# A change to a kernel

A Trainium2 kernel in raw Bass. Each change is traced through the code before it is run; then its result is given, and at the end why.

## The inputs

The reference program's inputs, by name, type and shape:

~~~text
L0_attn_x: float32 [4, 1024, 128]
L0_attn_Wq: float32 [128, 1024]
L0_attn_bq: float32 [1024]
L0_attn_Wk: float32 [128, 1024]
L0_attn_bk: float32 [1024]
L0_attn_Wv: float32 [128, 1024]
L0_attn_bv: float32 [1024]
L0_attn_Wo: float32 [1024, 128]
L0_attn_bo: float32 [128]
L0_ffn_gate_w: float32 [8, 128]
L0_ffn_expert_bias: float32 [8]
L0_ffn_w_up: float32 [8, 512, 128]
L0_ffn_w_down: float32 [8, 128, 512]
~~~

## The kernel

This version passes the check below. Parts that the changes do not touch are left out, as marked.

~~~python
from contextlib import ExitStack
import numpy as np
import concourse.bass as bass
# ... lines 4 to 17 stand in the diff
H, DH = 16, 64
HD = H * DH
NHP = HD // P
VZ = DH + 1
# ... lines 22 to 24 left out
F32, F16, BF16 = mybir.dt.float32, mybir.dt.float16, mybir.dt.bfloat16
I32, U32 = mybir.dt.int32, mybir.dt.uint32
ALU = mybir.AluOpType
ACT = mybir.ActivationFunctionType
AX_X = mybir.AxisListType.X
# ... lines 30 to 33 left out
FEATURE = 2.0 ** -14
BIAS_ONE = 2.0 ** 11
XSCALE = 4096.0
W_UP, W_DOWN, W_QKV, W_OUT = range(4)
def constants():
# ... lines 39 to 41 left out
    trig_rows = np.concatenate([np.tile(cos, (DH, 1)), np.tile(sin, (DH, 1))], 0)
    trig_cols = np.stack([cos.reshape(-1, P).T, sin.reshape(-1, P).T], 1).astype(f)
    trig_cols = np.repeat(trig_cols[:, :, :, None], 2, 3)
# ... lines 45 to 51 stand in the diff
        "c_trig_rows": trig_rows,
# ... lines 53 to 56 left out
        "c_rank": np.tile(np.arange(E, 0, -1, dtype=f), (P, 1)),
# ... lines 58 to 62 left out
def build(nc, d):
    with ExitStack() as ctx:
        def sb(name, shape, dt=F32):
            return ctx.enter_context(nc.sbuf_tensor(name, shape, dt))
# ... lines 67 to 69 left out
        xnh = sb("xnh", [P, NTILE, D])
# ... lines 71 to 88 left out
        rank = sb("rank", [P, E])
# ... lines 90 to 105 left out
        logits = sb("logits", [P, NTILE, E])
        gw = sb("gw", [P, NTILE, E])
# ... lines 108 to 133 stand in the diff
        var4 = sb("var4", [P, TPB])
# ... lines 135 to 144 left out
        xn_new = sb("xn_new", [P, TPB, D])
# ... lines 146 to 149 left out
        def carve(arena):
            at = [0]
            def take(n, dt=F32):
                words = n * mybir.dt.size(dt) // 4
                view = arena[:, at[0]:at[0] + words]
                at[0] += words
                assert at[0] <= arena.shape[1], at[0]
                return view if dt == F32 else view.bitcast(dt)
            return take
        take = carve(arena_c)
        h32 = [take(PAIR * BLK) for _ in range(2)]
        h_hi = [take(PAIR * BLK, F16) for _ in range(4)]
# ... lines 162 to 168 stand in the diff
        take = carve(arena_b)
        xs_in = [take(2 * 2 * D, F16).rearrange("p (s f) -> p s f", s=2) for _ in range(3)]
        xs_T = [take(2 * 2 * P, F16) for _ in range(2)]
        y_sb = [take(2 * D).rearrange("p (s f) -> p s f", s=2) for _ in range(3)]
        yg = [take(TPB * 2 * D).rearrange("p (t s f) -> p t s f", t=TPB, s=2) for _ in range(2)]
        take = carve(arena_a)
# ... lines 175 to 178 left out
        take = carve(arena_b)
# ... lines 180 to 183 left out
        take = carve(arena_c)
# ... lines 185 to 193 left out
        bank = [ctx.enter_context(nc.psum_tensor(f"bank{i}", [P, 2, BLK], F32)) for i in range(4)]
# ... lines 195 to 198 left out
        ps_tr = bank[3][:, 1, :]
# ... lines 200 to 209 left out
        const_ready = sem("const_ready")
        first_stats, first_mean, first_var, first_rstd, first_norm, first_tr, first_hi = (
            sem(f"first_{n}") for n in "stats mean var rstd norm tr hi".split())
# ... lines 213 to 220 left out
        gate_mm, gate_read = sem("gate_mm"), sem("gate_read")
        gate_step, gate_exp, gate_in = sem("gate_step"), sem("gate_exp"), sem("gate_in")
        mask_ready, route_mm, route_step, route_read, route_done = (
            sem(n) for n in "mask_ready route_mm route_step route_read route_done".split())
        xhl_hi, xhl_lo = sem("xhl_hi"), sem("xhl_lo")
        xs_zero = [sem("xs_zero0"), sem("xs_zero1")]
        scat = [sem("scat0"), sem("scat1")]
        in_xs = [sem(f"in_xs{i}") for i in range(3)]
        out_ys = [sem(f"out_ys{i}") for i in range(3)]
# ... lines 230 to 249 left out
        HALF = NTILE // 2
        TPI = 8
        def first_ln_stats(v, half):
            v.wait_ge(in_x[half], 16)
# ... lines 254 to 256 left out
            v.wait_ge(first_stats, half + 1)
# ... lines 258 to 260 left out
            v.wait_ge(first_mean, half + 1)
# ... lines 262 to 264 left out
        def first_ln_power(g, half):
            g.wait_ge(first_var, half + 1)
# ... lines 267 to 269 left out
        def first_ln_apply(v, half):
            v.wait_ge(first_rstd, half + 1)
            with v.Fori(half * HALF // TPI, (half + 1) * HALF // TPI) as i:
                for t in range(TPI):
# ... lines 274 to 278 left out
                    if t % TPB == TPB - 1:
                        op.then_inc(first_norm, 1)
        def first_transpose(pe):
            pe.wait_ge(in_const, 16 * len(small))
            for n in range(NBLK):
                pe.wait_ge(first_norm, n + 1)
# ... lines 285 to 293 left out
        def first_copy(act):
            for n in range(NBLK):
                act.wait_ge(first_tr, n + 1)
                nc.scalar.activation(first_xT32[n], ps_first[n], ACT.Copy, scale=XSCALE).then_inc(first_hi, 1)
        def first_logits(v):
            for n in range(NBLK):
                v.wait_ge(gate_mm, n + 1)
                read_logits(v, n, ps_first[n], 2.0 / XSCALE)
        def read_logits(v, n, ps, scale=2.0):
# ... lines 303 to 313 stand in the diff
            for t in range(TPB):
# ... lines 315 to 321 left out
            nc.vector.tensor_scalar(var4[:], mv[:, :, 1], LN_EPS, 4.0, ALU.add, ALU.mult).then_inc(ln_var, 1)
        def ln_power(g, r, n):
            g.wait_ge(ln_var, turn(r, n) + 1)
            nc.gpsimd.tensor_tensor(rstdh[:], var4[:], minus_half[:, 0:TPB], ALU.pow).then_inc(ln_rstd, 1)
# ... lines 326 to 337 left out
        def ln_copy(act, r, n):
# ... lines 339 to 343 left out
                    act.wait_ge(ln_lo, n_was + 2)
# ... lines 345 to 352 stand in the diff
        def ln_low(v, n):
            v.wait_ge(ln_hi, turn(0, n) + 2)
# ... lines 355 to 364 stand in the diff
            for t in range(TPB):
                i = nc.tensor.matmul(ps_tr[:, t * E:(t + 1) * E], xT32[:, t * P:(t + 1) * P], gate_sb[:],
                                     start=True, stop=True)
            i.then_inc(gate_mm, 1)
        def gate_logits(v, r, n):
            v.wait_ge(gate_mm, r * NBLK + n + 1)
            read_logits(v, n, ps_tr)
        GATE_BEFORE = (0, 1, 3, 5, 7, 9, 11, 13, 15, 17)
# ... lines 373 to 381 stand in the diff
                step[0] += 1
                v.wait_ge(gate_step, step[0])
# ... lines 384 to 392 stand in the diff
                v.wait_ge(gate_exp, i + 1)
                then(nc.vector.tensor_reduce(col(0), gw_, AX_X, ALU.add))
                then(nc.vector.reciprocal(col(1), col(0)))
# ... lines 396 to 413 left out
            elif j == 8:
                then(nc.vector.scalar_tensor_tensor(col(5), col(2), GATE_EPS, col(4), ALU.add, ALU.add))
                then(nc.vector.reciprocal(col(5), col(5)))
            else:
                then(nc.vector.scalar_tensor_tensor(w12[:, 0, tiles], col(2), s_y[:, 0:1], col(5), ALU.mult, ALU.mult))
# ... lines 419 to 491 stand in the diff
            for t in tiles:
# ... lines 493 to 521 stand in the diff
            nc.gpsimd.tensor_tensor(frstdh[:], fvar4[:], minus_half[:, 0:TPB], ALU.pow).then_inc(f["fin_rstd"], 1)
        def combine(v, q):
# ... lines 524 to 545 left out
            nc.vector.tensor_scalar(fvar4[:], fmv[:, :, 1], LN_EPS, 4.0, ALU.add, ALU.mult).then_inc(f["fin_var"], 1)
        def finish_apply(v, q):
            tiles = slice((q % 8) * TPB, (q % 8 + 1) * TPB)
            v.wait_ge(f["fin_rstd"], q + 1)
            for t in range(TPB):
                i = nc.vector.tensor_scalar(zt[:, t, :], zt[:, t, :], fmv[:, t, 0:1], frstdh[:, t:t + 1],
# ... lines 552 to 562 stand in the diff
                if G:
                    pe.wait_ge(f["x_copied"], G)
                for part in range(2):
                    for s in range(2):
                        at = (2 * part + s) * P
                        i = nc.tensor.transpose(ps_x[:, at:at + P], xs_in[G % 3][:, s, part * D:(part + 1) * D], ident_h[:])
                i.then_inc(f["x_tr"], 1)
            def expert_at(packs, p):
                at = ((packs[p // 8] >> (3 * (p % 8))) & 7) * I
# ... lines 572 to 584 left out
            def down(G, at_e):
                pe.wait_ge(f["lo_done"], G + 1)
                if G > 1:
                    pe.wait_ge(f["y_used"], G - 1)
# ... lines 589 to 598 left out
            if k == 0:
                route_product(pe, 0)
                route_product(pe, 1)
                pe.wait_ge(w_dn_ready, 1)
            else:
# ... lines 604 to 621 stand in the diff
                    if k and i % 2 == 0:
# ... lines 623 to 626 left out
                        if p == 10:
                            pe.wait_ge(gate_read, 2 * NBLK)
# ... lines 629 to 637 stand in the diff
                        nc.scalar.activation(h32[G % 2], ps_pre[G % 2][:, :, :].rearrange("p c t -> p (c t)"), ACT.Gelu,
                                             scale=s_pre[:, 0:1]).then_inc(f["gelu_done"], 1)
                        act.wait_ge(f["gelu_done"], G + 1)
                        if G > 3:
# ... lines 642 to 648 stand in the diff
                            ln_copy(act, 1, NBLK - 1)
                        if p == 5:
                            gating_exp(act, 3)
        def ffn_dve(v, k):
            def copy_in(G):
                v.wait_ge(f["x_tr"], G + 1)
                if G > 1:
                    v.wait_ge(f["up_done"], G - 1)
                nc.vector.tensor_copy(xs_T[G % 2], ps_x).then_inc(f["x_copied"], 1)
# ... lines 658 to 661 left out
            def take_y(G):
                v.wait_ge(f["down_done"], G + 1)
                if G > 2:
# ... lines 665 to 679 stand in the diff
                            v.wait_ge(a["att_x"], NBLK)
# ... lines 681 to 683 left out
                        if p == 4:
                            ln_split(v, NBLK - 1)
                            gate_logits(v, 1, NBLK - 1)
                            gating(v, 3, 0)
                        if 6 <= p < 9:
                            for j in range(3 * (p - 6) + 1, 3 * (p - 6) + 4):
# ... lines 690 to 751 stand in the diff
                if G > 2:
                    sp.wait_ge(f["x_tr"], G - 2)
# ... lines 754 to 760 stand in the diff
            for i in (2 * k, 2 * k + 1):
                if i % 2 == 0:
# ... lines 763 to 776 stand in the diff
                    sp.wait_ge(f["fin_x"], 8 + n + 1)
                    tiles = slice(n * TPB, (n + 1) * TPB)
                    sp.dma_start(rows[:, tiles, :], x_tok[:, tiles, :]).then_inc(out_done, 16)
# ... lines 780 to 787 left out
        def project_q(pe, n, hp, s, js=range(3)):
# ... lines 789 to 814 left out
        def rest_of_v(pe, hp, s):
            pe.wait_ge(a["v_hi_done"], s + 1)
            nc.tensor.matmul(ps_pj[(5 * hp + 4) % 2].rearrange("p (c f) -> p c f", f=DH), minus_i[:], v_hi[:, :, 0:DH],
# ... lines 818 to 823 stand in the diff
            project_tok(pe, 0, 0, 0, 1)
# ... lines 825 to 838 left out
            def step_body(n, hp):
# ... lines 840 to 852 left out
                for h in range(2):
                    for c in range(TPB):
                        at = 2 * c + h
# ... lines 856 to 864 left out
                if hp:
                    if hp == 5 and n:
# ... lines 867 to 879 stand in the diff
                    project_tok(pe, n, hp + 1, s + 1, 0)
# ... lines 881 to 885 left out
                for h in range(2):
                    for c in range(TPB):
                        at = h * BLK + c * P
# ... lines 889 to 893 left out
                for h in range(2):
                    for c in range(TPB):
                        at, z = h * BLK + c * P, (2 * c + h) * VZ
# ... lines 897 to 919 left out
                if hp == 5:
# ... lines 921 to 930 stand in the diff
                    for hp in range(NHP):
# ... lines 932 to 934 left out
        def attention_act(act):
# ... lines 936 to 943 left out
            def high(dst, src, ready, value, done, scale=1.0):
                act.wait_ge(ready, value)
                nc.scalar.activation(dst, src, ACT.Copy, scale=scale).then_inc(done, 1)
# ... lines 947 to 951 left out
            def v_low(hp, s):
                act.wait_ge(a["v_rest"], s + 1)
                nc.scalar.activation(v_lo[:, :, 0:DH], ps_pj[(5 * hp + 4) % 2].rearrange("p (c f) -> p c f", f=DH), ACT.Copy,
                                     scale=FEATURE).then_inc(a["v_lo_done"], 1)
            def q_high(s):
                high(q_hi, arena_a[:, 0:2 * BLK], a["q_trig_done"], s + 1, a["q_hi_done"])
            def copy_out(s):
                act.wait_ge(a["otr_done"], s + 1)
                nc.scalar.activation(oT[:, 0:BLK], ps_tr, ACT.Copy).then_inc(a["ot_copied"], 1)
            def ahead(n, hp, do):
                if hp < NHP - 1:
                    do(hp + 1)
                else:
# ... lines 965 to 971 stand in the diff
            v_high(0, 0)
            q_high(0)
            v_low(0, 0)
            for b in range(B):
                for u in range(UPB):
                    n = b * UPB + u
                    for hp in range(NHP):
# ... lines 979 to 985 left out
                        nc.scalar.activation(s_hi[:, 2 * VZ:], s_pref, ACT.Copy).then_inc(a["s_hi_done"], 1)
# ... lines 987 to 992 left out
                        ahead(n, hp, lambda to: k_high(s + 1))
# ... lines 994 to 1004 stand in the diff
                                ln_copy(act, 1, n - 1)
            copy_out(last_step(NBLK - 1))
        def attention_dve(v):
# ... lines 1008 to 1015 left out
            def k_low(s):
                v.wait_ge(a["k_hi_done"], s + 1)
                nc.vector.tensor_tensor(k_lo, k_trig, k_hi, ALU.subtract).then_inc(a["k_lo_done"], 1)
# ... lines 1019 to 1028 left out
            def step_body(n, u, hp):
# ... lines 1030 to 1048 left out
                nc.vector.tensor_tensor(probs_lo, probs, probs_hi, ALU.subtract).then_inc(a["probs_lo_done"], 1)
# ... lines 1050 to 1067 left out
            def beside(n, hp):
# ... lines 1069 to 1071 left out
                        ln_stats(v, 1, n - 1)
# ... lines 1073 to 1079 stand in the diff
                    if hp == 3:
                        finish_apply(v, late)
                    if hp == 4:
                        v.wait_ge(f["fin_x"], late + 1)
# ... lines 1084 to 1095 stand in the diff
            k_features(0, 0, 0)
# ... lines 1097 to 1113 left out
        def add_attention(v, n):
            x = x_tok[:, bass.ds(n * TPB, TPB), :].rearrange("p t d -> p (t d)")
            v.wait_ge(a["op_done"], NHP * n + NHP)
            nc.vector.scalar_tensor_tensor(x, ps_op, s_att[:, 0:1], x, ALU.mult, ALU.add).then_inc(a["att_sum"], 1)
        def attention_pool(g):
# ... lines 1119 to 1131 left out
            for b in range(B):
                for u in range(UPB):
                    n = b * UPB + u
                    for hp in range(NHP):
# ... lines 1136 to 1150 left out
                                add_bias(n - 1)
# ... lines 1152 to 1166 stand in the diff
            i = nc.vector.tensor_reduce(largest[:, col:col + 1], src, AX_X, ALU.max, apply_absolute_value=True)
# ... lines 1168 to 1177 left out
        def power_of_two(v, col, src):
            at = slice(col, col + 1)
# ... lines 1180 to 1196 left out
        def expert_weights_high(act, k):
            hi, raw, col = ((wup_hi[:], arena_a[:], W_UP), (flat_dn_hi, arena_b[:], W_DOWN))[k]
            act.wait_ge(scale_ready, k + 1)
            nc.scalar.activation(hi, raw, ACT.Copy, scale=s_w[:, col:col + 1]).then_inc(split_hi, 1)
        def expert_weights_low(v, col):
            hi, lo, raw, ready = ((wup_hi[:], wup_lo[:], arena_a[:], w_up_ready),
                                  (flat_dn_hi, flat_dn_lo, arena_b[:], w_dn_ready))[col]
            v.wait_ge(split_hi, col + 1)
            nc.vector.scalar_tensor_tensor(lo, raw, s_w[:, col:col + 1], hi, ALU.mult, ALU.subtract).then_inc(ready, 1)
# ... lines 1206 to 1268 left out
        def _(sp):
# ... lines 1270 to 1281 left out
            for j, name in enumerate(("wq", "wk", "wv", "wo")):
                sp.dma_start(arena_a[:, j * HD:(j + 1) * HD], d[name]).then_inc(in_att, 16)
            ffn_sync(sp, 0)
            ffn_sync(sp, 1)
            sp.wait_ge(out_done, 16 * NBLK)
# ... lines 1287 to 1320 left out
        def _(v):
# ... lines 1322 to 1331 left out
            v.wait_ge(in_const, 16 * len(small))
# ... lines 1333 to 1343 stand in the diff
            for i in range(2):
# ... lines 1345 to 1356 left out
        def _(pe):
            first_transpose(pe)
            pe.wait_ge(const_ready, 1)
            pe.wait_ge(gate_read, NBLK)
# ... lines 1361 to 1364 left out
def kernel(L0_attn_x, L0_attn_Wq, L0_attn_bq, L0_attn_Wk, L0_attn_bk, L0_attn_Wv, L0_attn_bv, L0_attn_Wo, L0_attn_bo,
# ... lines 1366 to 1383 left out
    arrays = {n: np.ascontiguousarray(v) for n, v in arrays.items()}
    nc = bacc.Bacc("TRN2", target_bir_lowering=False, num_devices=1)
# ... lines 1386 to 1392 stand in the diff
    return r.results[0]["out_x"].reshape(B, T, D)
~~~

## The check

Each version is built for the chip and then run in the instruction-level simulator with its race detector on. The run must end, and the outputs must be finite and agree with the reference within bounds. A version can fail by a data race, a semaphore race, a deadlock, NaN or inf, wrong values, a read of memory that it has not written, or a refusal by the build. The simulator fills memory that was never written with NaN and refuses most reads of bytes that still belong to an earlier tile.

## Change 1, to the kernel above

~~~diff
--- before.py
+++ after.py
@@ -4,14 +4,20 @@
 from concourse import mybir
 P = 128
 B, T, D = 4, 1024, 128
+E, I, TOPK = 8, 512, 2
 NTOK = B * T
 NTILE = NTOK // P
 TPB = 4
 BLK = TPB * P
 NBLK = NTOK // BLK
-E, I, TOPK = 8, 512, 2
 CH = I // P
-SLOTS, NPAIR, NTABLE = 24 * 2 * P, 23, 24
+SEG_BLOCKS = (3, 5, 5, 3)
+SEG_TILES = tuple(TPB * n for n in SEG_BLOCKS)
+SEG_START = (0, SEG_TILES[0], 0, SEG_TILES[2])
+SEG_END = (3, 8, 13, 16)
+PAIRS = tuple(n + E - 1 for n in SEG_TILES)
+FIRST_PAIR = (0, PAIRS[0], PAIRS[0] + PAIRS[1], sum(PAIRS[:3]), sum(PAIRS))
+SLOTS, NTABLE, WIDEST = 28 * 2 * P, 32, max(SEG_TILES)
 PAIR = 2
 NP = CH // PAIR
 NPB = E * NP
@@ -45,7 +51,7 @@
     i, j = np.arange(P)[None, :], np.arange(P)[:, None]
     decay = np.where(j <= i, np.cos(np.pi / (2.0 * T) * (i - j)), 0.0).astype(f)
     slot_tile = np.tile((np.arange(NTABLE) * 2 * P).astype(f), (P, 1))
-    keep = np.tile((np.arange(E * NTILE // 2) % (NTILE // 2) != 0).astype(f), (P, 1))
+    keep = np.concatenate([np.tile((np.arange(E * n) % n != 0).astype(f), (P, 1)) for n in SEG_TILES[:2]], 1)
     digit = np.tile((8.0 ** (np.arange(NTABLE) % 8)).astype(f), (P, 1))
     below = (np.arange(P)[:, None] < np.arange(P)[None, :]).astype(f)
     return {
@@ -108,26 +114,26 @@
         gt = sb("gt", [P, NTILE, E])
         gsel = sb("gsel", [P, NTILE, E])
         gcol = sb("gcol", [P, 6, NTILE])
-        xhl = sb("xhl", [P, 2, NTILE // 2, 2 * D], F16)
+        xhl = sb("xhl", [P, NTILE, 2 * D], F16)
         w12 = sb("w12", [P, 2, NTILE])
         below_b, ones_b = sb("below_b", [P, P], BF16), sb("ones_b", [P, P], BF16)
-        slot_tile = sb("slot_tile", [P, NTABLE])
-        keep = sb("keep", [P, E, NTILE // 2])
+        route_raw = sb("route_raw", [P, 2 * NTABLE + E * NTILE + P])[:]
+        slot_tile, keep, below, digit = (route_raw[:, at:at + n] for at, n in (
+            (0, NTABLE), (NTABLE, E * NTILE), (NTABLE + E * NTILE, P), (NTABLE + E * NTILE + P, NTABLE)))
         ones8 = sb("ones8", [P, E])
-        rt_mask = sb("rt_mask", [P, E, NTILE // 2], BF16)
-        rt_tot = sb("rt_tot", [P, E, NTILE // 2])
-        rt_incl = sb("rt_incl", [P, E, NTILE // 2])
-        rt_base = sb("rt_base", [P, E, NTILE // 2])
-        rt_prod = sb("rt_prod", [P, NTILE // 2, E])
+        rt_mask_w = sb("rt_mask", [P, E * WIDEST], BF16)
+        rt_tot_w = sb("rt_tot", [P, E * WIDEST])
+        rt_incl_w = sb("rt_incl", [P, E * WIDEST])
+        rt_base_w = sb("rt_base", [P, E * WIDEST])
+        rt_prod_w = sb("rt_prod", [P, E * WIDEST])
         rt_int = sb("rt_int", [P, E], I32)
         rt_pad, rt_end = sb("rt_pad", [P, E]), sb("rt_end", [P, E])
         arena_wide = sb("rt_reached", [P, NTABLE, E])[:]
-        rt_slot = sb("rt_slot", [P, 2, NTILE // 2])
+        rt_slot_w = sb("rt_slot", [P, 2, WIDEST])
         rt_tile = sb("rt_tile", [P, NTABLE])
-        slot_idx = sb("slot_idx", [P, 2, 2, NTILE // 2], U32)
-        tile_e = sb("tile_e", [P, 2, 3], I32)
-        rt_pack = sb("rt_pack", [P, 3])
-        digit = sb("digit", [P, NTABLE])
+        slot_idx = sb("slot_idx", [P, 2, 2, WIDEST], U32)
+        tile_e = sb("tile_e", [P, 2, NTABLE // 8], I32)
+        rt_pack = sb("rt_pack", [P, NTABLE // 8])
         zt = sb("zt", [P, TPB, D])
         st6 = sb("st6", [P, TPB, 6])
         mv = sb("mv", [P, TPB, 2])
@@ -162,7 +168,6 @@
         h_lo = [take(PAIR * BLK, F16) for _ in range(4)]
         take = carve(arena_c)
         first_xT32 = [take(BLK) for _ in range(NBLK)]
-        route_raw = take(2 * NTABLE + E * NTILE // 2 + P)
         bk_row, bv_row = take(HD), take(HD)
         bias_part = take(HD, F16)
         zeros = take(8 * P, F16)
@@ -303,11 +308,14 @@
             nc.vector.scalar_tensor_tensor(
                 logits[:, bass.ds(n * TPB, TPB), :], ps[:, 0:TPB * E].rearrange("p (t e) -> p t e", t=TPB), scale,
                 gbias[:].unsqueeze(1).to_broadcast([P, TPB, E]), ALU.mult, ALU.add).then_inc(gate_read, 1)
-        EARLY = NBLK // 2
+        EARLY = SEG_BLOCKS[0]
+        LATE = NBLK - EARLY
+        def seg_tiles(i):
+            return slice(SEG_START[i], SEG_START[i] + SEG_TILES[i])
         LN_ORDER = [(0, n) for n in range(EARLY)]
-        for n in range(EARLY):
+        for n in range(LATE):
             LN_ORDER += [(1, n), (0, EARLY + n)]
-        LN_ORDER += [(1, n) for n in range(EARLY, NBLK)]
+        LN_ORDER += [(1, n) for n in range(LATE, NBLK)]
         def turn(r, n):
             return LN_ORDER.index((r, n))
         def ln_stats(v, r, n):
@@ -345,8 +353,7 @@
             act.wait_ge(ln_tr, turn(r, n) + 1)
             nc.scalar.activation(xT32[:], ps_tr, ACT.Copy)
             if r:
-                half, at = divmod(n, NBLK // 2)
-                nc.scalar.activation(xhl[:, half, at * TPB:(at + 1) * TPB, 0:D], xn_new[:], ACT.Copy, scale=XSCALE)
+                nc.scalar.activation(xhl[:, n * TPB:(n + 1) * TPB, 0:D], xn_new[:], ACT.Copy, scale=XSCALE)
                 nc.scalar.activation(xnh[:, n * TPB:(n + 1) * TPB, :], xn_new[:], ACT.Copy).then_inc(ln_hi, 1)
             else:
                 nc.scalar.activation(xT_hi[:, blk_cols(n)], ps_tr, ACT.Copy, scale=XSCALE).then_inc(ln_hi, 1)
@@ -355,10 +362,9 @@
             nc.vector.scalar_tensor_tensor(xT_lo[:, blk_cols(n)], xT32[:], XSCALE, xT_hi[:, blk_cols(n)],
                                            ALU.mult, ALU.subtract).then_inc(ln_lo, 1)
         def ln_split(v, n):
-            half, at = divmod(n, NBLK // 2)
-            tiles = slice(at * TPB, (at + 1) * TPB)
+            tiles = slice(n * TPB, (n + 1) * TPB)
             v.wait_ge(ln_hi, turn(1, n) + 2)
-            nc.vector.scalar_tensor_tensor(xhl[:, half, tiles, D:2 * D], xn_new[:], XSCALE, xhl[:, half, tiles, 0:D],
+            nc.vector.scalar_tensor_tensor(xhl[:, tiles, D:2 * D], xn_new[:], XSCALE, xhl[:, tiles, 0:D],
                                            ALU.mult, ALU.subtract).then_inc(xhl_lo, 1)
         def gate_product(pe, n):
             pe.wait_ge(ln_hi, turn(1, n) + 2)
@@ -373,9 +379,9 @@
         GATE_STEPS = 19
         GATE_PIECES = 10
         def gating(v, i, j):
-            tiles = slice((i % 2) * HALF, (i % 2 + 1) * HALF)
+            tiles, width = seg_tiles(i), SEG_TILES[i]
             lg, gw_, gt_, gs = logits[:, tiles, :], gw[:, tiles, :], gt[:, tiles, :], gsel[:, tiles, :]
-            ranks = rank[:].unsqueeze(1).to_broadcast([P, HALF, E])
+            ranks = rank[:].unsqueeze(1).to_broadcast([P, width, E])
             step = [GATE_STEPS * i + GATE_BEFORE[j]]
             def then(ins):
                 ins.then_inc(gate_step, 1)
@@ -384,9 +390,9 @@
             def col(c):
                 return gcol[:, c, tiles]
             def wide(c):
-                return col(c).unsqueeze(2).to_broadcast([P, HALF, E])
+                return col(c).unsqueeze(2).to_broadcast([P, width, E])
             if j == 0:
-                v.wait_ge(gate_read, NBLK // 2 * (i + 1))
+                v.wait_ge(gate_read, SEG_END[i])
                 then(nc.vector.tensor_reduce(col(0), lg, AX_X, ALU.max))
                 nc.vector.tensor_tensor(gt_, lg, wide(0), ALU.subtract).then_inc(gate_in, 1)
             elif j == 1:
@@ -419,73 +425,80 @@
                 then(nc.vector.scalar_tensor_tensor(w12[:, 1, tiles], col(4), s_y[:, 0:1], col(5), ALU.mult, ALU.mult))
                 if i:
                     v.wait_ge(route_mm, i)
-                nc.vector.tensor_tensor(rt_mask[:].rearrange("p e t -> p t e"), gs, gt_, ALU.add
+                nc.vector.tensor_tensor(rt_mask_w[:, 0:E * width].rearrange("p (e t) -> p t e", e=E), gs, gt_, ALU.add
                                         ).then_inc(mask_ready, 1)
             assert step[0] == GATE_STEPS * i + (GATE_BEFORE + (GATE_STEPS,))[j + 1], (j, step[0])
         def gating_exp(act, i):
-            tiles = slice((i % 2) * HALF, (i % 2 + 1) * HALF)
+            tiles = seg_tiles(i)
             act.wait_ge(gate_in, i + 1)
             nc.scalar.activation(gw[:, tiles, :], gt[:, tiles, :], ACT.Exp).then_inc(gate_exp, 1)
         def route_product(pe, i):
             pe.wait_ge(mask_ready, i + 1)
             if i:
                 pe.wait_ge(route_read, i)
-            mask = rt_mask[:].rearrange("p e t -> p (e t)")
-            nc.tensor.matmul(ps_tr[:, 0:P], below_b[:], mask, start=True, stop=True)
-            nc.tensor.matmul(ps_tr[:, P:2 * P], ones_b[:], mask, start=True, stop=True).then_inc(route_mm, 1)
+            width = E * SEG_TILES[i]
+            mask = rt_mask_w[:, 0:width]
+            nc.tensor.matmul(ps_tr[:, 0:width], below_b[:], mask, start=True, stop=True)
+            nc.tensor.matmul(ps_tr[:, width:2 * width], ones_b[:], mask, start=True, stop=True).then_inc(route_mm, 1)
         ROUTE_STEPS = 16
         def route(v, i):
-            half = i % 2
-            tiles = slice(half * HALF, (half + 1) * HALF)
+            half, tiles, count = i % 2, seg_tiles(i), SEG_TILES[i]
+            width = E * count
+            rt_tot, rt_incl, rt_base = (w[:, 0:width].rearrange("p (e t) -> p e t", e=E)
+                                        for w in (rt_tot_w, rt_incl_w, rt_base_w))
+            rt_prod = rt_prod_w[:, 0:width].rearrange("p (t e) -> p t e", e=E)
+            rt_slot = rt_slot_w[:, :, 0:count]
+            keep_at = half * E * SEG_TILES[0] if i < 2 else (1 - half) * E * SEG_TILES[0]
+            kept = keep[:, keep_at:keep_at + width]
             step = [ROUTE_STEPS * i]
             def then(ins):
                 ins.then_inc(route_step, 1)
                 step[0] += 1
                 v.wait_ge(route_step, step[0])
             def flat(t3):
-                return t3[:].rearrange("p e t -> p (e t)")
+                return t3.rearrange("p e t -> p (e t)")
             v.wait_ge(route_mm, i + 1)
-            then(nc.vector.tensor_copy(flat(rt_tot), ps_tr[:, P:2 * P]))
-            then(nc.vector.tensor_tensor_scan(flat(rt_incl), flat(keep), flat(rt_tot), 0.0, ALU.mult, ALU.add))
-            nc.vector.tensor_scalar(rt_int[:], rt_incl[:, :, HALF - 1], float(2 * P - 1), None, ALU.add)
-            nc.vector.tensor_tensor(flat(rt_base), flat(rt_incl), ps_tr[:, 0:P], ALU.add).then_inc(route_read, 1)
+            then(nc.vector.tensor_copy(flat(rt_tot), ps_tr[:, width:2 * width]))
+            then(nc.vector.tensor_tensor_scan(flat(rt_incl), kept, flat(rt_tot), 0.0, ALU.mult, ALU.add))
+            nc.vector.tensor_scalar(rt_int[:], rt_incl[:, :, count - 1], float(2 * P - 1), None, ALU.add)
+            nc.vector.tensor_tensor(flat(rt_base), flat(rt_incl), ps_tr[:, 0:width], ALU.add).then_inc(route_read, 1)
             v.wait_ge(route_read, i + 1)
             nc.vector.tensor_tensor(flat(rt_base), flat(rt_base), flat(rt_tot), ALU.subtract)
             then(nc.vector.tensor_scalar(rt_int[:], rt_int[:], 0x0FFFFF00, None, ALU.bitwise_and))
             then(nc.vector.tensor_copy(rt_pad[:], rt_int[:]))
             then(nc.vector.tensor_tensor_scan(rt_end[:], ones8[:], rt_pad[:], 0.0, ALU.mult, ALU.add))
             then(nc.vector.tensor_tensor(rt_pad[:], rt_end[:], rt_pad[:], ALU.subtract))
-            then(nc.vector.tensor_tensor(rt_base[:], rt_base[:], rt_pad[:].unsqueeze(2).to_broadcast([P, E, HALF]),
+            then(nc.vector.tensor_tensor(rt_base, rt_base, rt_pad[:].unsqueeze(2).to_broadcast([P, E, count]),
                                          ALU.add))
             for choice, picked in enumerate((gsel, gt)):
-                then(nc.vector.tensor_tensor(rt_prod[:], picked[:, tiles, :], rt_base[:].rearrange("p e t -> p t e"),
+                then(nc.vector.tensor_tensor(rt_prod, picked[:, tiles, :], rt_base.rearrange("p e t -> p t e"),
                                              ALU.mult))
-                then(nc.vector.tensor_reduce(rt_slot[:, choice, :], rt_prod[:], AX_X, ALU.add))
-            then(nc.vector.tensor_copy(slot_idx[:, half, :, :], rt_slot[:]))
+                then(nc.vector.tensor_reduce(rt_slot[:, choice, :], rt_prod, AX_X, ALU.add))
+            then(nc.vector.tensor_copy(slot_idx[:, half, :, 0:count], rt_slot))
             reached = arena_wide
-            then(nc.vector.tensor_tensor(reached, slot_tile[:].unsqueeze(2).to_broadcast([P, NTABLE, E]),
+            then(nc.vector.tensor_tensor(reached, slot_tile.unsqueeze(2).to_broadcast([P, NTABLE, E]),
                                          rt_end[:].unsqueeze(1).to_broadcast([P, NTABLE, E]), ALU.is_ge))
             then(nc.vector.tensor_reduce(rt_tile[:], reached, AX_X, ALU.add))
-            then(nc.vector.scalar_tensor_tensor(rt_tile[:], rt_tile[:], float(E - 1), digit[:], ALU.min, ALU.mult))
+            then(nc.vector.scalar_tensor_tensor(rt_tile[:], rt_tile[:], float(E - 1), digit, ALU.min, ALU.mult))
             then(nc.vector.tensor_reduce(rt_pack[:], rt_tile[:].rearrange("p (g u) -> p g u", u=8), AX_X, ALU.add))
             nc.vector.tensor_copy(tile_e[:, half, :], rt_pack[:]).then_inc(route_done, 1)
             assert step[0] == ROUTE_STEPS * (i + 1), step[0]
         def stored(g, slot):
             return 16 * len([x for x in range(g) if x % 3 == slot])
         def split_high(act, i):
-            half = i % 2
-            act.wait_ge(first_norm, (NBLK // 2) * (half + 1))
-            nc.scalar.activation(xhl[:, half, :, 0:D], xnh[:, half * HALF:(half + 1) * HALF, :], ACT.Copy, scale=XSCALE
+            tiles = seg_tiles(i)
+            act.wait_ge(first_norm, SEG_END[i])
+            nc.scalar.activation(xhl[:, tiles, 0:D], xnh[:, tiles, :], ACT.Copy, scale=XSCALE
                                  ).then_inc(xhl_hi, 1)
         def split_low(v, i):
-            half = i % 2
+            tiles = seg_tiles(i)
             v.wait_ge(xhl_hi, i + 1)
-            nc.vector.scalar_tensor_tensor(xhl[:, half, :, D:2 * D], xnh[:, half * HALF:(half + 1) * HALF, :], XSCALE,
-                                           xhl[:, half, :, 0:D], ALU.mult, ALU.subtract).then_inc(xhl_lo, 1)
+            nc.vector.scalar_tensor_tensor(xhl[:, tiles, D:2 * D], xnh[:, tiles, :], XSCALE,
+                                           xhl[:, tiles, 0:D], ALU.mult, ALU.subtract).then_inc(xhl_lo, 1)
         def scatter(g, i, tiles):
             half, k = i % 2, i // 2
             if tiles[0] == 0:
-                g.wait_ge(xhl_lo, (1, 2, 2 + NBLK // 2, 2 + NBLK)[i])
+                g.wait_ge(xhl_lo, (1, 2, 2 + SEG_BLOCKS[2], 2 + NBLK)[i])
                 g.wait_ge(route_done, i + 1)
                 if k == 0:
                     g.wait_ge(xs_zero[half], 16)
@@ -493,29 +506,32 @@
                 for choice in range(2):
                     nc.gpsimd.indirect_dma_start(
                         d["xs"][half], bass.IndirectOffsetOnAxis(slot_idx[:, half, choice, t:t + 1], axis=0),
-                        xhl[:, half, t, :], None).then_inc(scat[half], 16)
+                        xhl[:, SEG_START[i] + t, :], None).then_inc(scat[half], 16)
         def add_input(g, i):
-            tiles = slice((i % 2) * HALF, (i % 2 + 1) * HALF)
+            tiles = seg_tiles(i)
             nc.gpsimd.tensor_tensor(x_tok[:, tiles, :], x_tok[:, tiles, :], xnh[:, tiles, :], ALU.add
                                     ).then_inc(f["x_sum"], 1)
+        def seg_of(q):
+            return len([end for end in SEG_END if end <= q])
         def rows_of(q):
             if EARLY <= q < NBLK:
-                late = xhl[:, 1, :, :].rearrange("p (b t) f -> p b (t f)", b=2)[:, q % 2, :].bitcast(F32)
+                late = xhl[:, NTILE // 2:NTILE, :].rearrange("p (b t) f -> p b (t f)", b=2)[:, q % 2, :].bitcast(F32)
                 return late.rearrange("p (t s f) -> p t s f", t=TPB, s=2)
             return yg[q % 2]
         def gather(g, q, parts=range(2 * TPB)):
-            i, half = q // 4, (q // 4) % 2
+            i = seg_of(q)
+            half, first = i % 2, SEG_END[i] - SEG_BLOCKS[i]
             if 0 in parts:
-                if q % 4 == 0:
+                if q == first:
                     for slot in range(3):
-                        g.wait_ge(out_ys[slot], stored(NPAIR * (i + 1), slot))
+                        g.wait_ge(out_ys[slot], stored(FIRST_PAIR[i + 1], slot))
                 if q > 1:
                     g.wait_ge(f["comb_done"], q - 1)
             for part in parts:
                 t, choice = divmod(part, 2)
-                at = (q % 4) * TPB + t
+                at = (q - first) * TPB + t
                 nc.gpsimd.indirect_dma_start(
-                    rows_of(q)[:, t, choice, :], None, d["ys"][half],
+                    rows_of(q)[:, t, choice, :], None, d["ys"][half][0:2 * P * PAIRS[i], :],
                     bass.IndirectOffsetOnAxis(slot_idx[:, half, choice, at:at + 1], axis=0)).then_inc(gath[q % 2], 16)
         def finish_power(g, q):
             g.wait_ge(f["fin_var"], q + 1)
@@ -552,11 +568,11 @@
                                             ALU.subtract, ALU.mult)
             i.then_inc(f["fin_z"], 1)
             v.wait_ge(f["fin_z"], q + 1)
-            v.wait_ge(f["x_sum"], q // 4 + 1)
+            v.wait_ge(f["x_sum"], seg_of(q) + 1)
             nc.vector.tensor_tensor(x_tok[:, tiles, :], x_tok[:, tiles, :], zt[:], ALU.add).then_inc(f["fin_x"], 1)
-        def spread(p, lag):
-            return p >= lag and (p - lag) % 4 == 0 and (p - lag) // 4 < NBLK // 2
-        PAIRS_AND_MORE = NPAIR + 8
+        def spread(p, lag, i):
+            return p >= lag and (p - lag) % 4 == 0 and (p - lag) // 4 < SEG_BLOCKS[i - 1]
+        MORE = 8
         def ffn_pe(pe, k):
             def turn_in(G):
                 pe.wait_ge(in_xs[G % 3], 16 * (G // 3 + 1))
@@ -604,18 +620,18 @@
                 pe.wait_ge(route_read, 3)
             for i in (2 * k, 2 * k + 1):
                 pe.wait_ge(route_done, i + 1)
-                packs = [pe.value_load(tile_e[0:1, i % 2, g:g + 1], min_val=0, max_val=2 ** 24 - 1) for g in range(3)]
-                turn_in(NPAIR * i)
-                turn_in(NPAIR * i + 1)
-                for p in range(PAIRS_AND_MORE if i % 2 else NPAIR + 2):
-                    G = NPAIR * i + p
-                    if p < NPAIR:
+                packs = [pe.value_load(tile_e[0:1, i % 2, g:g + 1], min_val=0, max_val=2 ** 24 - 1) for g in range(NTABLE // 8)]
+                turn_in(FIRST_PAIR[i])
+                turn_in(FIRST_PAIR[i] + 1)
+                for p in range(PAIRS[i] + (MORE if i % 2 else 2)):
+                    G = FIRST_PAIR[i] + p
+                    if p < PAIRS[i]:
                         up(G, expert_at(packs, p))
-                    if 2 <= p < NPAIR + 2:
+                    if 2 <= p < PAIRS[i] + 2:
                         down(G - 2, expert_at(packs, p - 2))
-                    if p < NPAIR - 2:
+                    if p < PAIRS[i] - 2:
                         turn_in(G + 2)
-                    if k == 0 and i % 2 and spread(p, 14):
+                    if k == 0 and i % 2 and spread(p, 14, i):
                         if p == 14:
                             pe.wait_ge(route_read, 2)
                         ln_transpose(pe, 0, (p - 14) // 4)
@@ -629,9 +645,9 @@
                             route_product(pe, 3)
         def ffn_act(act, k):
             for i in (2 * k, 2 * k + 1):
-                for p in range(PAIRS_AND_MORE if i % 2 else NPAIR):
-                    G = NPAIR * i + p
-                    if p < NPAIR:
+                for p in range(PAIRS[i] + (MORE if i % 2 else 0)):
+                    G = FIRST_PAIR[i] + p
+                    if p < PAIRS[i]:
                         act.wait_ge(f["up_done"], G + 1)
                         if G > 1:
                             act.wait_ge(f["lo_done"], G - 1)
@@ -642,7 +658,7 @@
                             act.wait_ge(f["down_done"], G - 3)
                         nc.scalar.activation(h_hi[G % 4], h32[G % 2], ACT.Copy, scale=s_h[:, 0:1]
                                              ).then_inc(f["hi_act"], 1)
-                    if k == 0 and i % 2 and spread(p, 14):
+                    if k == 0 and i % 2 and spread(p, 14, i):
                         ln_copy(act, 0, (p - 14) // 4)
                     if k and i % 2 == 0:
                         if p == 2:
@@ -665,15 +681,15 @@
                     v.wait_ge(out_ys[G % 3], 16 * (G // 3))
                 nc.vector.tensor_copy(y_sb[G % 3].rearrange("p s f -> p (s f)"), ps_y[G % 2]).then_inc(f["y_used"], 1)
             for i in (2 * k, 2 * k + 1):
-                copy_in(NPAIR * i)
-                copy_in(NPAIR * i + 1)
-                for p in range(PAIRS_AND_MORE if i % 2 else NPAIR + 2):
-                    G, q = NPAIR * i + p, 4 * (i - 1)
-                    if 2 <= p < NPAIR + 2:
+                copy_in(FIRST_PAIR[i])
+                copy_in(FIRST_PAIR[i] + 1)
+                for p in range(PAIRS[i] + (MORE if i % 2 else 2)):
+                    G, q = FIRST_PAIR[i] + p, 4 * (i - 1)
+                    if 2 <= p < PAIRS[i] + 2:
                         take_y(G - 2)
-                    if p < NPAIR - 2:
+                    if p < PAIRS[i] - 2:
                         copy_in(G + 2)
-                    if p < NPAIR:
+                    if p < PAIRS[i]:
                         low(G)
                     if k and i % 2 == 0:
                         if p == 0:
@@ -690,62 +706,59 @@
                                 gating(v, 3, j)
                         if p == 10:
                             route(v, 3)
-                    if i % 2 and spread(p, 9):
+                    if i % 2 and spread(p, 9, i):
                         b = (p - 9) // 4
                         finish_apply(v, q + b)
                         if k == 0:
                             v.wait_ge(f["fin_x"], q + b + 1)
                             ln_stats(v, 0, b)
-                    if i % 2 and spread(p, 6):
+                    if i % 2 and spread(p, 6, i):
                         combine(v, q + (p - 6) // 4)
-                    if i % 2 and k == 0 and spread(p, 12):
+                    if i % 2 and k == 0 and spread(p, 12, i):
                         ln_apply(v, 0, (p - 12) // 4)
-                    if i % 2 and k == 0 and spread(p, 15):
+                    if i % 2 and k == 0 and spread(p, 15, i):
                         ln_low(v, (p - 15) // 4)
             if k:
-                for q in range(NBLK + EARLY, 2 * NBLK):
+                for q in range(SEG_END[2], SEG_END[3]):
                     combine(v, q)
                     finish_apply(v, q)
         def ffn_pool(g, k):
-            def finishing(q, power, norm):
-                gather(g, q)
-                if power is not None:
-                    finish_power(g, power)
-                if k == 0 and norm is not None:
-                    ln_power(g, 0, norm % 8)
             if k == 0:
                 scatter(g, 0, range(0, 10))
                 reduce_largest(g, 2, 9, 2)
-                scatter(g, 0, range(10, HALF))
-                scatter(g, 1, range(0, HALF))
+                scatter(g, 0, range(10, SEG_TILES[0]))
+                scatter(g, 1, range(0, SEG_TILES[1]))
                 add_input(g, 0)
                 add_input(g, 1)
+                gather(g, 0)
+                for q in range(1, EARLY):
+                    gather(g, q)
+                    finish_power(g, q - 1)
+                    if q > 1:
+                        ln_power(g, 0, q - 2)
+                ln_power(g, 0, EARLY - 2)
+                finish_power(g, EARLY - 1)
+                ln_power(g, 0, EARLY - 1)
             else:
                 ln_power(g, 1, NBLK - 1)
                 add_input(g, 2)
-                scatter(g, 3, range(0, HALF))
+                scatter(g, 3, range(0, SEG_TILES[3]))
                 add_input(g, 3)
-            q = 8 * k
-            finishing(q, None, None)
-            finishing(q + 1, q, None)
-            finishing(q + 2, q + 1, q)
-            finishing(q + 3, q + 2, q + 1)
-            for b in (2, 3):
-                if b == 3:
-                    finish_power(g, q + 3)
-                if k == 0:
-                    ln_power(g, 0, b)
-            if k:
-                finishing(q + 4, None, None)
-                finishing(q + 5, q + 4, None)
-                finishing(q + 6, q + 5, None)
-                finishing(q + 7, q + 6, None)
-                finish_power(g, q + 7)
+                for i in (2, 3):
+                    first = SEG_END[i] - SEG_BLOCKS[i]
+                    gather(g, first)
+                    for q in range(first + 1, SEG_END[i]):
+                        gather(g, q)
+                        finish_power(g, q - 1)
+                    finish_power(g, SEG_END[i] - 1)
         def ffn_sync(sp, k):
+            def place(G):
+                i = len([first for first in FIRST_PAIR[1:] if first <= G])
+                return i, G - FIRST_PAIR[i]
             def load(G):
-                i, p = divmod(G, NPAIR)
+                i, p = place(G)
                 if p == 0:
-                    sp.wait_ge(scat[i % 2], 16 * 2 * HALF * (k + 1))
+                    sp.wait_ge(scat[i % 2], 16 * 2 * (SEG_TILES[i] if i < 2 else NTILE))
                     if i == 2:
                         sp.wait_ge(a["sc_done"], NHP * NBLK)
                         sp.wait_ge(a["q_trig_done"], NHP * NBLK)
@@ -754,7 +767,7 @@
                 rows = d["xs"][i % 2][2 * P * p:2 * P * (p + 1), :]
                 sp.dma_start(xs_in[G % 3], rows.rearrange("(s p) f -> p s f", p=P)).then_inc(in_xs[G % 3], 16)
             def store(G):
-                i, p = divmod(G, NPAIR)
+                i, p = place(G)
                 sp.wait_ge(f["y_used"], G + 1)
                 rows = d["ys"][i % 2][2 * P * p:2 * P * (p + 1), :]
                 sp.dma_start(rows.rearrange("(s p) f -> p s f", p=P), y_sb[G % 3]).then_inc(out_ys[G % 3], 16)
@@ -763,14 +776,14 @@
                     if k == 0:
                         sp.wait_ge(w_dn_ready, 1)
                     for p in range(3):
-                        load(NPAIR * i + p)
-                for p in range(NPAIR + 3):
-                    if p + 3 < NPAIR:
-                        load(NPAIR * i + p + 3)
-                    elif i % 2 == 0 and p < NPAIR:
-                        load(NPAIR * (i + 1) + p + 3 - NPAIR)
+                        load(FIRST_PAIR[i] + p)
+                for p in range(PAIRS[i] + 3):
+                    if p + 3 < PAIRS[i]:
+                        load(FIRST_PAIR[i] + p + 3)
+                    elif i % 2 == 0 and p < PAIRS[i]:
+                        load(FIRST_PAIR[i] + p + 3)
                     if p >= 3:
-                        store(NPAIR * i + p - 3)
+                        store(FIRST_PAIR[i] + p - 3)
             if k:
                 rows = d["out"].rearrange("(t p) d -> p t d", p=P)
                 for n in range(NBLK):
@@ -818,6 +831,7 @@
                              start=False, stop=True, skip_group_check=True).then_inc(a["v_rest"], 1)
         def attention_pe(pe):
             pe.wait_ge(w_att_ready, 1)
+            pe.wait_ge(f["y_used"], FIRST_PAIR[2])
             pe.wait_ge(ln_lo, 2)
             project_q(pe, 0, 0, 0)
             project_tok(pe, 0, 0, 0, 0)
@@ -867,13 +881,13 @@
                         pe.wait_ge(ln_hi, turn(1, n - 1) + 2)
                     if hp == 6:
                         pe.wait_ge(gate_read, NBLK + n)
+                    if n == 6 and hp == 4:
+                        pe.wait_ge(route_read, 3)
                     transpose_out(s - 1)
                 else:
                     if n > 0:
-                        if 1 < n <= EARLY + 1:
+                        if 1 < n <= LATE + 1:
                             pe.wait_ge(ln_hi, turn(0, EARLY + n - 2) + 2)
-                        if n == 6:
-                            pe.wait_ge(route_read, 3)
                         transpose_out(last_step(n - 1))
                 if hp < NHP - 1:
                     project_q(pe, n, hp + 1, s + 1, (2,))
@@ -921,10 +935,10 @@
                     if n > 0:
                         gate_product(pe, n - 1)
                 if hp == 7:
-                    if 0 < n <= EARLY:
+                    if 0 < n <= LATE:
                         ln_transpose(pe, 0, EARLY + n - 1)
-                    if n == 5:
-                        route_product(pe, 2)
+                if n == 6 and hp == 3:
+                    route_product(pe, 2)
             for b in range(B):
                 for u in range(UPB):
                     n = b * UPB + u
@@ -965,7 +979,7 @@
                     if n < NBLK - 1:
                         do(0)
             for slot in range(3):
-                act.wait_ge(out_ys[slot], stored(2 * NPAIR, slot))
+                act.wait_ge(out_ys[slot], stored(FIRST_PAIR[2], slot))
             relu_q(0, 0, range(3))
             k_high(0)
             act.wait_ge(a["s_zero"], 1)
@@ -994,11 +1008,10 @@
                         ahead(n, hp, lambda to: v_high(to, s + 1))
                         ahead(n, hp, lambda to: q_high(s + 1))
                         ahead(n, hp, lambda to: v_low(to, s + 1))
-                        if hp == 0:
-                            if n == 5:
-                                gating_exp(act, 2)
+                        if n == 5 and hp == 6:
+                            gating_exp(act, 2)
                         if hp == 7:
-                            if 0 < n <= EARLY:
+                            if 0 < n <= LATE:
                                 ln_copy(act, 0, EARLY + n - 1)
                         if hp == 4:
                             if n > 0:
@@ -1073,7 +1086,7 @@
                 if hp == 2:
                     if n > 0:
                         ln_apply(v, 1, n - 1)
-                if 0 < n <= EARLY:
+                if 0 < n <= LATE:
                     late = EARLY + n - 1
                     if hp == 0:
                         combine(v, late)
@@ -1084,12 +1097,14 @@
                         ln_stats(v, 0, late)
                     if hp == 6:
                         ln_apply(v, 0, late)
-                if 1 < n <= EARLY + 1 and hp == 0:
+                if 1 < n <= LATE + 1 and hp == 0:
                     ln_low(v, EARLY + n - 2)
-                if n == 5:
-                    for j in ((0,), (), (1, 2), (3, 4), (5, 6), (7,), (8,), (9,))[hp]:
+                if n == 5 and hp == 6:
+                    gating(v, 2, 0)
+                if n == 6 and hp < 4:
+                    for j in ((1, 2), (3, 4, 5), (6, 7), (8, 9))[hp]:
                         gating(v, 2, j)
-                if n == 6 and hp == 0:
+                if n == 6 and hp == 4:
                     route(v, 2)
             nc.vector.memset(v_hi[:, :, DH:VZ], ONE)
             nc.vector.memset(v_lo[:, :, DH:VZ], 0.0).then_inc(a["s_zero"], 1)
@@ -1152,15 +1167,15 @@
                         if hp == 1:
                             if n > 0:
                                 ln_power(g, 1, n - 1)
-                        if n < EARLY:
+                        if n < LATE:
                             gather(g, EARLY + n, (hp,))
-                        if 0 < n <= EARLY and hp == 1:
+                        if 0 < n <= LATE and hp == 1:
                             finish_power(g, EARLY + n - 1)
-                        if 0 < n <= EARLY and hp == 4:
+                        if 0 < n <= LATE and hp == 4:
                             ln_power(g, 0, EARLY + n - 1)
-                        at = 8 * (n - 6) + hp - 1
-                        if at >= 0:
-                            scatter(g, 2, (at + 1,) if at else (0, 1))
+                        at = 2 * (NHP * (n - 6) + hp - 5)
+                        if 0 <= at < SEG_TILES[2]:
+                            scatter(g, 2, range(at, min(at + 2, SEG_TILES[2])))
             add_bias(NBLK - 1)
         TINY = float(2.0 ** -99)
         def largest_of(v, col, src, last=False):
@@ -1333,11 +1348,7 @@
             v.wait_ge(zeroed, 2)
             nc.vector.tensor_copy(ident_h[:], ident[:])
             nc.vector.tensor_scalar(minus_i[:], ident[:], -1.0 / FEATURE, None, ALU.mult)
-            at = NTABLE
-            nc.vector.tensor_copy(slot_tile[:], route_raw[:, 0:at])
-            nc.vector.tensor_copy(keep[:].rearrange("p e t -> p (e t)"), route_raw[:, at:at + E * NTILE // 2])
-            nc.vector.tensor_copy(below_b[:], route_raw[:, at + E * NTILE // 2:at + E * NTILE // 2 + P])
-            nc.vector.tensor_copy(digit[:], route_raw[:, at + E * NTILE // 2 + P:]).then_inc(const_ready, 1)
+            nc.vector.tensor_copy(below_b[:], below).then_inc(const_ready, 1)
             v.wait_ge(const_ready, 1)
             first_logits(v)
             scale_down(v)
@@ -1386,7 +1397,7 @@
     d = {n: nc.dram_tensor(f"in_{n}", v.shape, mybir.dt.from_np(v.dtype), kind="ExternalInput").ap()
          for n, v in arrays.items()}
     d["xs"] = [nc.dram_tensor(f"xs{i}", (SLOTS, 2 * D), F16, kind="Internal").ap() for i in range(2)]
-    d["ys"] = [nc.dram_tensor(f"ys{i}", (NPAIR * 2 * P, D), F32, kind="Internal").ap() for i in range(2)]
+    d["ys"] = [nc.dram_tensor(f"ys{i}", (max(PAIRS) * 2 * P, D), F32, kind="Internal").ap() for i in range(2)]
     d["out"] = nc.dram_tensor("out_x", (NTOK, D), F32, kind="ExternalOutput").ap()
     build(nc, d)
     r = run_bass_kernel_spmd(nc, [{f"in_{n}": v for n, v in arrays.items()}], core_ids=[0])
~~~

### Trace

1. Hunks in order.
- Constants: `SEG_BLOCKS = (3,5,5,3)`, `SEG_TILES = (12,20,20,12)`, `SEG_START = (0,12,0,20)`, `SEG_END = (3,8,13,16)`, `PAIRS = (19,27,27,19)`, `FIRST_PAIR = (0,19,46,73,92)`, NTABLE 32, SLOTS 28·256.
- `keep`: 96 + 160 columns.
- SBUF: `xhl` flat `[P,32,256]`; `route_raw` becomes its own tensor; `rt_mask`, `rt_tot`, `rt_incl`, `rt_base` and `rt_prod` have width 160.
- arena_c carve: `route_raw` removed, so `bk_row`, `bv_row`, `bias_part`, `zeros` move down.
- EARLY 3, LATE 5, `LN_ORDER` rebuilt.
- `ln_copy`, `ln_split`, `gating`, `route_product`, `route`, `split_*`, `scatter`, `add_input`: segment indexing; `ps_tr` up to 320 columns.
- `rows_of`, `gather`, `finish_apply`, `spread`: segment lookup.
- `ffn_pe/act/dve/pool/sync`: per-segment pair counts; the pool order is rewritten.
- Attention: a new `y_used` wait; routing of segment 2 moves to n=5..6; late blocks run for n=1..5.
- Constant copies removed; `ys` has 27·256 rows.

2. Pair counts. Segment 0 has 12·128·2 = 3072 choices = 12 pairs, plus padding of at most 7 for 8 experts: 19. Segment 1: 27 ≤ 28 slot pairs, ≤ NTABLE 32. `packs[p // 8]` reaches index 3 with 4 packs. `2*width` = 320 ≤ 512 columns of `ps_tr`. `keep_at`: i=0→0, i=1→96, i=2→96 (period 20), i=3→0 (period 12). All match the segment widths.

3. Scatter counts. `scat[0]`: segment 0 gives 16·2·12, segment 2 adds 20 tiles, total 16·2·32 = `16*2*NTILE`. `scat[1]`: 20 then 12, also 32. In `attention_pool`, `at` = 0 at (6,5), 2 and 4 at (6,6), (6,7), 6 at (7,0), 18 at (7,6); tiles 0..19 are each scattered once. `xhl_lo` ≥ 2+5 means `ln_split` 0..4, tiles 0..19. Consistent.

4. Late gathers against `xhl`. `rows_of(q)` for q=3..7 uses tiles 16..23 (even q) or 24..31 (odd q). gather(7) runs in n=4 into tiles 24..31, gather(6) in n=3 into 16..23. `ln_copy(act, 1, 4)` writes tiles 16..19 at n=5, hp=4. combine(6) runs on DVE at n=4, hp=0, and `ln_copy(1,4)` follows `ln_tr`, which follows `ln_apply(v,1,4)` at n=5, hp=2, later in the DVE stream. combine(7) at n=5, hp=0 precedes `ln_apply(1,6)`. The first late gather waits `out_ys` for `stored(46)`, downstream of the `scat[1]` wait, so scatter 1 has finished reading tiles 12..31. Closed by those chains, given the unseen increments inside `combine`.

5. `q = 4 * (i - 1)` in `ffn_dve`. For i=1, q=0 with `SEG_BLOCKS[0]` = 3 blocks: 0..2. For i=3, q=8 with `SEG_BLOCKS[2]` = 5: 8..12, then the tail 13..15. The indices are right. Do all trips exist? For i=3 the loop is `range(19 + 8)`, p ≤ 26. `combine` at p = 6,10,14,18,22; `finish_apply` at p = 9,13,17,21,25. All five fit.

6. Pool order for k=0 against DVE. Pool: gather0, gather1, finish_power0, gather2, finish_power1, ln_power0, ln_power1, finish_power2, ln_power2. DVE for i=1: p6 combine0, p9 finish0 and ln_stats0, p10 combine1, p12 ln_apply0, p13 finish1 and ln_stats1, p14 combine2, p16 ln_apply1, p17 finish2, p20 ln_apply2. ln_apply0 needs ln_power0, behind finish_power1, which needs combine1 (p10): met. finish2 needs finish_power2, behind ln_power1, which needs ln_stats1 (p13): met. gather2 waits `comb_done` ≥ 1. No cycle.

7. Pool k=1 against the sync queue. gather(8) waits `stored(73)`. On SP, i=2: loads of 73,74,75 are issued at p=24..26; load(73) waits `scat[1]` for scatter 3, which Pool issues before gather(8) and which needs `route_done` ≥ 4 from DVE at i=2, p=10. gather(13) waits `stored(92)`; stores of segment 3 need `take_y` up to p=20 of i=3 on DVE, while DVE needs finish_power(8..11) by p=21, all placed before gather(13). combine(10) at p14 needs gather(10), which needs `comb_done` ≥ 9 from p6. No cycle.

8. Routing of segment 2. `gating(v,2,0)` at n=5, hp=6 waits `gate_read` ≥ 13, i.e. `gate_logits(1,4)`. PE runs `gate_product(pe,4)` at n=5, hp=5 and waits at hp=6 for `gate_read` ≥ 8+5 = 13. The hp at which DVE calls `gate_logits` is left out; if it stood after the gating call in hp=6, DVE would wait on itself. The printed lines do not decide this. ACT: `gating_exp(act,2)` stands after the `ahead` calls of hp=6, waiting for `gate_in` from DVE `beside(5,6)`; the position of `beside` in the DVE step is left out.

9. `ps_tr` at n=6. `route_product(pe,2)` at the end of hp=3 waits `mask_ready` ≥ 3 from `gating(v,2,9)` in `beside(6,3)`, then writes `ps_tr[:, 0:320]`. Earlier in hp=3 `transpose_out(s-1)` wrote `ps_tr`, and `copy_out` on ACT reads it. Is the overwrite ordered after that read? `route_product` waits only `mask_ready` and `route_read`. In the old place the call stood at hp=7 after the same kind of `transpose_out`; `gate_product` and `ln_transpose` also write `ps_tr` at step ends, so an `ot_copied` wait in lines 897 to 919 may be general or may be conditioned on hp. Those lines are left out.

10. Other users of `ps_tr` in that window. The r=1 norm runs `ln_apply(v,1,n-1)` at hp=2 and `ln_copy(act,1,n-1)` at hp=4, so `ln_transpose(pe,1,5)` falls between, at about hp=3 or 4 of n=6. PE waits `ln_hi` ≥ `turn(1,n-1)+2` only at hp=5, before `transpose_out`; this places the transpose after `transpose_out` of hp=4, since otherwise that call would clobber it. At n=6, hp=4 `pe.wait_ge(route_read, 3)` precedes `transpose_out`, hence also the norm transpose. `route_read` reaches 3 in `route(v,2)` in `beside(6,4)`. Does DVE reach `beside(6,4)` without PE work of step (6,4) issued after that wait? The old pair was `route(v,2)` at (6,0) with the PE wait at (6,0) before `transpose_out`: the same relative position in the step. The wait in the `if hp:` branch sits at the matching point.

11. `ln_hi` wait at hp=0 for n=2..6: `turn(0, 3+n-2)`, blocks 3..7, copied by ACT at hp=7 of n-1. `ln_low(3)` runs at n=2, hp=0; block 3 is projected late in n=2. The old margin was one block larger; PE waits on `ln_lo` before the next block's `project_q` in left-out lines. `ln_lo` counts: `ln_low` 0..7 in block order, block 3 normed at n=1, hp=6..7, low half at (2,0), needed at (2,7). In time. `pe.wait_ge(ln_lo, 2)` still met.

12. Constants. `route_raw` width 64+256+128 = 448 matches slot_tile, keep, below, digit in the old copy order. The removed copies carried no waits; DVE reads follow `v.wait_ge(in_const, ...)`. The DMA into `route_raw` is left out.

13. Zeroing and NaN. `xs` has 7168 rows, 7 multiples of 1024; loads reach row 6911. The zeroing DMA from `zeros` (8·128 F16) is left out; whether it scales with SLOTS is not shown. Segment 3 gathers from rows 0..4863 of `ys[1]`, all stored. The moved arena_c views overlap `h32`/`h_hi` as before, at new offsets; their readers are unseen.

14. New wait `y_used` ≥ 46 orders attention's PSUM writes after the last `take_y`, replacing the slack lost now that the ln work ends at p=23 of 35.

15. Weighing. No printed line yields a certain fault; counts and cycles close. Open risks: the ACT read of `ps_tr` against `route_product(pe,2)` at hp=3, the place of `gate_logits` in DVE's stream, and zeroing of the larger `xs`. The riskiest new access is the hp=3 write to `ps_tr`; its later side is closed by `pe.wait_ge(route_read, 3)`, its earlier side rests on unseen lines. A pass is forecast by a narrow margin, a PSUM race being the next likeliest.

Verdict before the run: it passes the check (chance of passing: 50 in 100).

### Result

The version passed the check.

## Why change 1 passed

A near version failed with a data race:

~~~text
PsumBankConflict: PSUM bank conflict (core 0): PE WRITE(bank2) and the earlier DVE READ(bank2) both use PSUM bank 5, partitions 0-31, and nothing orders them: the earlier instruction is DVE instruction #499 and engine PE is only synchronized with DVE instructions through #498.
Prior Instruction I-5582 : DVE TensorCopy wait:S[out_ys2]>=224 out=[dt.float32@arena_b_set+1792:[[4096, 128], [1, 256]]] in=[dt.float32@bank2_set+512:[[1024, 128], [1, 256]]]  update:S[y_used]++1
[cut]
~~~

From that version to this one:

~~~diff
--- before.py
+++ after.py
@@ -832,4 +832,5 @@
         def attention_pe(pe):
             pe.wait_ge(w_att_ready, 1)
+            pe.wait_ge(f["y_used"], FIRST_PAIR[2])
             pe.wait_ge(ln_lo, 2)
             project_q(pe, 0, 0, 0)
~~~

The weak point is the hand-over of PSUM from `ffn_pe(pe, 0)` to `attention_pe`. The near version's message names a DVE copy waiting on `out_ys2>=224` and incrementing `y_used`. That is `take_y(44)`, since 44 % 3 = 2 and 16·(44 // 3) = 224. It reads bank 5 and runs at p=27 of segment 1.

Without the new line, PE's latest wait on DVE among the printed lines is `lo_done` ≥ 46 in `down(45)`. That covers `low(45)` at p=26, likely #498, just before #499. `ln_lo` ≥ 2 is already met at p=15. The PE write is not named; it is likely an early attention matmul.

The passing kernel had no such wait either. Its last `take_y` stood at p=24, ahead of `ln_apply(v, 0, 3)` in the same trip. `ln_transpose(pe, 0, 3)` at p=26 likely waited for that `ln_apply` in left-out lines. Now the last `ln_apply` is at p=20 and the last `take_y` at p=28.

`pe.wait_ge(f["y_used"], FIRST_PAIR[2])`, with value 46, covers `take_y(0..45)` before any attention matmul.

The rule comes from the Trainium skill, "PSUM — Partial Sum Buffer": two engines touching one bank × quadrant need a semaphore between them, or their accesses can collide. The message agrees. The kernel was not run on the chip.

The trace in hindsight. Step 14 held the deciding line, with correct counts (46; p=23 of 35). Step 15 nevertheless ranked the hp=3 write to `ps_tr` as riskiest.

Step 13 is false in "overlap `h32`/`h_hi`". Those end at word 4096 of `arena_c` (2·1024 + 4·512), where `first_xT32` (8·512) also ends. `bk_row` and `bv_row` therefore cover words 4096 to 6143, over `h_lo`.

Steps 4, 8, 9, 12 and 13 rested on left-out lines. Steps 10 and 11 guessed where the norm transpose and the block-3 projection stand. The pass settles three doubts, for the simulator only: `gate_logits` causes no self-wait, `route_product(pe, 2)` does not race on `ps_tr`, and `xs` is not read unwritten.

To carry over. When a change alters loop lengths or moves side work earlier within a phase, find the last read of each PSUM bank in that phase on each engine. Then check that a wait on TensorE still covers that read before the next phase's first matmul or transpose into the same bank and quadrant.
